# A change to a kernel

A Trainium2 kernel in raw Bass. Each change is traced through the code before it is run; then its result is given, and at the end why.

## The inputs

From the reference program:

~~~python
kernel_name = 'mk_vit_tower_cls_d4_tok_img256_r4_ffa447'
~~~

The reference program's inputs, by name, type and shape:

~~~text
x: float32 [2, 64, 128, 64]
cls_tok: float32 [1, 1, 64]
L0_tok_W: float32 [64, 1152]
L0_attn_x_mix: float32 [6, 64]
L0_attn_W_r: float32 [64, 64]
L0_attn_W_k: float32 [64, 64]
L0_attn_W_v: float32 [64, 64]
L0_attn_W_o: float32 [64, 64]
L0_attn_A_w: float32 [64, 64]
L0_attn_B_w: float32 [64, 64]
L0_attn_b_w: float32 [64]
L0_attn_A_a: float32 [64, 64]
L0_attn_B_a: float32 [64, 64]
L0_attn_b_a: float32 [64]
L0_attn_A_g: float32 [64, 128]
L0_attn_B_g: float32 [128, 64]
L0_attn_k_k: float32 [64]
L0_attn_k_a: float32 [64]
L0_attn_r_k: float32 [64]
L0_attn_gn_w: float32 [64]
L0_attn_gn_b: float32 [64]
L0_ffn_attention_mask: float32 [8, 1, 1, 1024]
L0_ffn_wr: float32 [64, 1]
L0_ffn_br: float32 [1]
L0_ffn_w1: float32 [64, 256]
L0_ffn_b1: float32 [256]
L0_ffn_w2: float32 [256, 64]
L0_ffn_b2: float32 [64]
L1_attn_Wq: float32 [64, 64]
L1_attn_bq: float32 [64]
L1_attn_Wk: float32 [64, 64]
L1_attn_bk: float32 [64]
L1_attn_Wv: float32 [64, 64]
L1_attn_bv: float32 [64]
L1_ffn_ln1_w: float32 [64]
L1_ffn_ln2_w: float32 [64]
L1_ffn_wq: float32 [64, 64]
L1_ffn_wk: float32 [32, 64]
L1_ffn_wv: float32 [32, 64]
L1_ffn_wo: float32 [64, 64]
L1_ffn_router_w: float32 [8, 64]
L1_ffn_w1: float32 [8, 170, 64]
L1_ffn_w2: float32 [8, 64, 170]
L1_ffn_w3: float32 [8, 170, 64]
L2_attn_w_qkv: float32 [192, 64]
L2_attn_w_proj: float32 [64, 64]
L2_attn_qn_w: float32 [2]
L2_attn_kn_w: float32 [2]
L2_ffn_router_w: float32 [32, 64]
L2_ffn_router_b: float32 [32]
L2_ffn_W1: float32 [32, 64, 16]
L2_ffn_b1: float32 [32, 16]
L2_ffn_W2: float32 [32, 16, 64]
L2_ffn_b2: float32 [32, 64]
L3_attn_wq: float32 [512, 65]
L3_attn_wv: float32 [512, 65]
L3_attn_wk: float32 [8, 64]
L3_attn_fanout_w: float32 [64, 65]
L3_attn_a2a: int32 [255]
L3_ffn_gate_w: float32 [64, 8]
L3_ffn_gate_b: float32 [8]
L3_ffn_w1: float32 [8, 64, 256]
L3_ffn_b1: float32 [8, 256]
L3_ffn_w2: float32 [8, 256, 64]
L3_ffn_b2: float32 [8, 64]
~~~

## The kernel

This version passes the check below. Parts that the changes do not touch are left out, as marked.

~~~python
from contextlib import ExitStack
import numpy as np
import concourse.bass as bass
from concourse import mybir
ALU = mybir.AluOpType
ACT = mybir.ActivationFunctionType
F32 = mybir.dt.float32
I32 = mybir.dt.int32
BF16 = mybir.dt.bfloat16
AX = mybir.AxisListType
B = 2
D = 64
# ... lines 13 to 16 left out
PADSEQ = P * NT
# ... lines 18 to 30 left out
        self.eng, self.sem, self.n = eng, sem, 0
# ... lines 32 to 91 left out
    c["c_half"] = np.stack([half == 0, half == 1], 1).astype(np.float32)
    win = np.zeros((128, 47), np.float32)
    win[:64, 15] = 1.0
    win[64:, 31] = 1.0
    c["c_window"] = win
    own, rows = np.zeros((128, OWN), np.float32), np.zeros((OWN, 128), np.float32)
    maxed = np.array([MAXED[4 * (r % 16) + r // 32] for r in range(128)])
    for k in range(3):
        for h in range(2):
            own[64 * h:64 * h + 64, 32 * k + h] = -1.0
            rows[32 * k + h] = maxed & (half == h)
    c["c_own"], c["c_rows"] = own, rows
    ex = np.zeros((64, 8 * 170), np.float32)
    for k in range(24):
        ex[k, (k % 8) * 170:(k % 8 + 1) * 170] = 1.0
    c["c_expand"] = ex
    return c
def bc(ap, n):
    return ap.unsqueeze(1).to_broadcast([ap.shape[0], n, ap.shape[1]])
def bcl(ap, w):
    return ap.unsqueeze(2).to_broadcast([ap.shape[0], ap.shape[1], w])
class Core:
    def __init__(self, nc, A, ctx):
        self.nc, self.A, self.ctx = nc, A, ctx
# ... lines 116 to 121 stand in the diff
        return (ctx or self.ctx).enter_context(self.nc.sbuf_tensor(name, shape, dt))
    def sem(self, name):
        self.sems.append(self.nc.alloc_semaphore(name=name))
        return self.sems[-1]
    def recycle_semaphores(self):
        with self.nc.Block() as block:
            @block.gpsimd
# ... lines 129 to 134 stand in the diff
    for g in range(NG):
        if free is not None:
            free(g)
        for j in range(3):
            ins = nc.tensor.transpose(K.ps[0:cols, g, j * rows:(j + 1) * rows], src(3 * g + j),
                                      K.ident[0:rows, 0:rows])
        ins.then_inc(done, 1)
def pair_transposes(nc, K, x, done):
    for u in range(T // 2):
        ins = nc.tensor.transpose(K.ps[:, u // 3, (u % 3) * P:(u % 3 + 1) * P],
                                  x[:, 2 * u:2 * u + 2, :].rearrange("p a b -> p (a b)"), K.ident[0:P, 0:P])
        if u % 3 == 2:
            ins.then_inc(done, 1)
def layernorm_dve(nc, dve, link, x, out, tmp, st, var_ready, std_ready, eps=1e-5):
    w = x.shape[2]
    link(nc.vector.tensor_reduce(st[:, 0, :], x, AX.X, ALU.add))
    link(nc.vector.tensor_scalar(st[:, 0, :], st[:, 0, :], 1.0 / w, None, ALU.mult))
    link(nc.vector.tensor_tensor(out, x, bcl(st[:, 0, :], w), ALU.subtract))
    link(nc.vector.tensor_tensor(tmp, out, out, ALU.mult))
    link(nc.vector.tensor_reduce(st[:, 1, :], tmp, AX.X, ALU.add))
    nc.vector.tensor_scalar(st[:, 1, :], st[:, 1, :], 1.0 / w, eps, ALU.mult, ALU.add).then_inc(var_ready, 1)
    dve.wait_ge(std_ready, 1)
    link(nc.vector.reciprocal(st[:, 3, :], st[:, 2, :]))
    link(nc.vector.tensor_tensor(out, out, bcl(st[:, 3, :], w), ALU.mult))
def root_act(nc, act, st, var_ready, std_ready, n=1):
    act.wait_ge(var_ready, n)
    nc.scalar.activation(st[:, 2, :], st[:, 1, :], ACT.Sqrt).then_inc(std_ready, 1)
class ProjectionInputs:
    LOADS = 12
    ORDER = ((0, "W_r", 0, 64), (2, "W_k", 64, 64), (3, "W_v", 128, 64), (1, "A_w", 192, 64),
             (4, "A_a", 256, 64), (5, "A_g", 320, 128))
    def __init__(self, K, ctx):
        sb = lambda n, s: K.sb("rf_" + n, s, ctx=ctx)
        self.x2, self.xc, self.tmp = sb("x2", [P, T, 128]), sb("xc", [P, T, 64]), sb("tmp", [P, NT, 64])
        self.st, self.mix = sb("st", [P, 4, T]), sb("mix", [128, 6])
        self.WA, self.BB, self.BG = sb("WA", [128, 512]), sb("BB", [128, 128]), sb("BG", [128, 64])
# ... lines 171 to 177 stand in the diff
        pool.wait_ge(self.nil, 2)
        pool.wait_ge(self.b_in, 48)
    def load(self, nc, sp, A):
        for half in range(2):
            rows = slice(64 * half, 64 * half + 64)
            for _, name, c, n in self.ORDER:
                sp.dma_start(self.WA[rows, c:c + n], A["L0_attn_" + name]).then_inc(self.w_in, 16)
            with nc.allow_non_contiguous_dma(reason="six columns"):
                sp.dma_start(self.mix[rows, :], A["L0_attn_x_mix"].rearrange("i d -> d i")).then_inc(self.mix_in, 16)
        sp.wait_ge(self.nil, 1)
        sp.dma_start(self.BB[0:64, 0:64], A["L0_attn_B_w"]).then_inc(self.b_in, 16)
        sp.dma_start(self.BB[64:128, 64:128], A["L0_attn_B_a"]).then_inc(self.b_in, 16)
        sp.dma_start(self.BG[:], A["L0_attn_B_g"]).then_inc(self.b_in, 16)
    def mixed(self, nc, dve, link):
        dve.wait_ge(self.mix_in, 32)
        link(nc.vector.tensor_scalar(self.mix[0:64, :], self.mix[0:64, :], -1.0, 1.0, ALU.mult, ALU.add))
        dve.wait_ge(self.w_in, 16 * self.LOADS)
        for i, _, c, n in self.ORDER:
            link(nc.vector.tensor_scalar(self.WA[:, c:c + n], self.WA[:, c:c + n], self.mix[:, i:i + 1], None,
                                         ALU.mult))
    def variance(self, nc, link, h, b, var_ready):
        t = slice(NT * b, NT * b + NT)
        x, st = self.xc[:, t], self.st
        link(nc.vector.tensor_reduce(st[:, 0, t], h[:, t], AX.X, ALU.add))
# ... lines 202 to 218 left out
def stage_embed(nc, K, A, R):
    with ExitStack() as ctx:
        sb = lambda n, s: K.sb("em_" + n, s, ctx=ctx)
        sem = lambda n: K.sem("em_" + n)
# ... lines 223 to 227 left out
        XT = sb("XT", [128, COLS])
        w_in, id_in, x_in, pad_ok, cls_in = (sem("w_in"), sem("id_in"), [sem("x_in0"), sem("x_in1")], sem("pad_ok"),
                                             sem("cls_in"))
        wc_ps, wc_sb = sem("wc_ps"), sem("wc_sb")
        emb_ps, emb_sb, tr_ps, edge_ok = sem("emb_ps"), sem("emb_sb"), sem("tr_ps"), sem("edge_ok")
        h_ok, chain, var_ready, std_ready = sem("h_ok"), sem("chain"), sem("var"), sem("std")
        ps = K.ps
        x = A["x"]
        with nc.Block() as block:
            @block.sync
            def _(sp):
                W = A["L0_tok_W"].rearrange("(a g) (s c) -> g s a c", g=4, c=64)
                for g in range(4):
                    for twice in range(2):
                        sp.dma_start(WS[18 * g:18 * g + 18, :, twice], W[g]).then_inc(w_in, 16)
                sp.dma_start(dft[:], A["c_dft"]).then_inc(w_in, 16)
                for b in range(2):
                    sp.dma_start(xs[0:64, b], x[b, :, 0:72, :]).then_inc(x_in[b], 16)
                    sp.dma_start(xs[64:128, b, 0:64], x[b, :, 64:128, :]).then_inc(x_in[b], 16)
                sp.dma_start(K.ident[:], A["c_ident"]).then_inc(id_in, 16)
                sp.dma_start(id2[:], A["c_ident2"]).then_inc(id_in, 16)
                for b in range(2):
                    sp.dma_start(XT[0:64, b * PADSEQ:b * PADSEQ + 1],
                                 A["cls_tok"][0, 0, :].unsqueeze(1)).then_inc(cls_in, 16)
# ... lines 252 to 258 stand in the diff
                    act.wait_ge(wc_ps, i + 1)
                    nc.scalar.copy(Wc[:, :, 32 * i:32 * i + 32].rearrange("p l o -> p o l"),
                                   ps[:, 2 + i, :].rearrange("p (o l) -> p o l", l=16)).then_inc(wc_sb, 1)
                for g in range(NG):
                    act.wait_ge(tr_ps, g + 1)
                    nc.scalar.copy(K.h[:, 3 * g:3 * g + 3, :].rearrange("p a b -> p (a b)"),
                                   ps[0:P, g % 3, 0:192]).then_inc(h_ok, 1)
                    if g == 2:
                        R.root(nc, act, 0, var_ready, std_ready)
            @block.vector
            def _(dve):
                link = Chain(dve, chain)
                for b in range(2):
                    nc.vector.memset(XT[64:128, b * PADSEQ:b * PADSEQ + 1], 0.0)
                    nc.vector.memset(XT[:, b * PADSEQ + SEQ:(b + 1) * PADSEQ], 0.0).then_inc(edge_ok, 1)
                for b in range(2):
                    dve.wait_ge(x_in[b], 32)
                    nc.vector.tensor_copy(xs[64:128, b, 64:72],
                                          xs[64:128, b, 63:64, :].to_broadcast([64, 8, 64])).then_inc(pad_ok, 1)
                for b in range(2):
                    for half in range(2):
                        dve.wait_ge(emb_ps, b + 1)
                        XV = XT[:, b * PADSEQ + 1:b * PADSEQ + SEQ].rearrange("p (v n) -> p v n", n=16)
                        nc.vector.tensor_copy(XV[:, :, 8 * half:8 * half + 8],
                                              ps[:, 4 + 2 * b + half, :].rearrange("p (n v) -> p v n", v=64)
                                              ).then_inc(emb_sb, 1)
                    if b == 0:
                        R.mixed(nc, dve, link)
                        dve.wait_ge(h_ok, 3)
                        R.variance(nc, link, K.h, 0, var_ready)
                    else:
                        link(R.normed(nc, dve, link, 0, std_ready))
# ... lines 291 to 327 left out
def stage_rwkv(nc, K, A):
    outer = ExitStack()
    with outer:
        sb = lambda n, s: K.sb("rw_" + n, s, ctx=outer)
# ... lines 332 to 335 left out
        with ExitStack() as front:
            R = ProjectionInputs(K, front)
            stage_embed(nc, K, A, R)
            rwkv_projections(nc, K, A, TM, pre, R)
# ... lines 340 to 350 left out
def rwkv_projections(nc, K, A, TM, pre, R):
    with ExitStack() as ctx:
        sb = lambda n, s: K.sb("rp_" + n, s, ctx=ctx)
        sem = lambda n: K.sem("rp_" + n)
        ps = K.ps
        WA, BB, BG, S, x2 = R.WA, R.BB, R.BG, R.S, R.x2
# ... lines 357 to 365 left out
        with nc.Block() as block:
# ... lines 367 to 375 left out
            def _(dve):
                link = Chain(dve, chain)
                R.variance(nc, link, K.h, 1, var_ready)
                R.normed(nc, dve, link, 1, std_ready).then_inc(x_ready, 1)
# ... lines 380 to 395 left out
            def _(act):
# ... lines 397 to 400 left out
                R.root(nc, act, 1, var_ready, std_ready)
# ... lines 402 to 454 left out
def rwkv_scaled(nc, K, A, TM, QT, BK, Y, bonus, F, pre):
    with ExitStack() as ctx:
        sb = lambda n, s: K.sb("rs_" + n, s, ctx=ctx)
        sem = lambda n: K.sem("rs_" + n)
        ps, ident = K.ps, K.ident
# ... lines 460 to 480 left out
        with nc.Block() as block:
# ... lines 482 to 522 left out
                act.wait_ge(cum_ps, 3)
                nc.scalar.activation(three(E3), ps[0:P, 3:6, 0:384], ACT.Exp).then_inc(e_ok, 1)
                act.wait_ge(cum_ps, 6)
                nc.scalar.activation(three(E1), ps[0:P, 0:3, 0:384], ACT.Exp).then_inc(e_ok, 1)
                nc.scalar.activation(three(E2), ps[0:P, 0:3, 0:384], ACT.Exp, scale=-1.0).then_inc(e_ok, 1)
                act.wait_ge(scaled, 1)
                nc.scalar.copy(KK2[:, :, 1], KK).then_inc(kk_twice, 1)
                act.wait_ge(scaled, 2)
                nc.scalar.copy(Rt2[:, :, 1], Rt).then_inc(r_twice, 1)
                for t in range(T):
                    act.wait_ge(tr_ps, t + 1)
                    nc.scalar.copy(flat(QT[:, t]), ps[:, t % 4, 0:GRP]).then_inc(tr_sb, 1)
                nc.scalar.activation(Y[:, :, 64:128], KK, ACT.Identity, scale=-1.0)
                act.wait_ge(f_sum, 1)
                nc.scalar.activation(F[:], F[:], ACT.Exp).then_inc(f_ok, 1)
            @block.tensor
            def _(pe):
                pe.wait_ge(c_in, 112)
                pe.wait_ge(gated, 1)
                for m in (1, 0):
                    for q in range(3):
                        nc.tensor.matmul(ps[0:P, 3 * m + q, 0:384], rel[:, m, :], TM[:, 6 * q:6 * q + 6, W_],
                                         start=True, stop=True).then_inc(cum_ps, 1)
                for c in range(NT):
                    for b in range(2):
# ... lines 548 to 553 stand in the diff
                for t in range(T):
                    if t >= 4:
                        pe.wait_ge(tr_sb, t - 3)
                    for j, src in enumerate((KK2, Rt2, BK)):
                        ins = nc.tensor.transpose(ps[:, t % 4, j * P:(j + 1) * P], flat(src[:, t]), ident[0:P, 0:P])
                    ins.then_inc(tr_ps, 1)
def rwkv_chunks(nc, K, A, TM, QT, Bt, Kt, Y, F, O, pre):
    with ExitStack() as ctx:
        sb = lambda n, s: K.sb("rc_" + n, s, ctx=ctx)
        ps, ident = K.ps, K.ident
        sem = lambda n: K.sem("rc_" + n)
        M4 = sb("M4", [P, T, 4, P])
        XF = sb("XF", [P, T, P])
        mask4, half, c_in = pre["mask4"], pre["half"], pre["chunks_in"]
        sub, eye = half[:, 6], half[:, 7]
        by_ps, by_sb = sem("bv_ps"), sem("bv_sb")
        flat = lambda a: a.rearrange("p a b -> p (a b)")
        LOW, HIGH, HB = slice(0, 64), slice(64, P), P - 64
        with ExitStack() as inner:
            si = lambda n, s: K.sb("rc_" + n, s, ctx=inner)
            XC = si("XC", [P, T, 2, 64])
            NL = si("NL", [P, 2, T, 64])
            T1 = si("T1", [P, NT, 2, 64])
            qk_ps, m_ok, xs_ok, x0, nl_ok, pch = (sem("qk_ps"), sem("m_ok"), sem("xs_ok"), sem("x0"), sem("nl"),
                                                  sem("pool_chain"))
# ... lines 579 to 582 left out
            with nc.Block() as block:
                @block.tensor
                def _(pe):
                    for t in range(T):
                        if t >= 4:
                            pe.wait_ge(m_ok, t - 3)
                        bank = 2 * (t % 4)
                        for k in range(2):
                            h = slice(64 * k, 64 * k + 64)
                            nc.tensor.matmul(ps[0:P, bank + k, 0:2 * P], QT[h, t, 2, :], flat(QT[h, t, 0:2, :]),
                                             start=True, stop=True)
                        nc.tensor.matmul(ps[0:P, bank, 2 * P:3 * P], QT[0:64, t, 0, :], QT[0:64, t, 2, :],
# ... lines 595 to 653 left out
                def _(dve):
                    tt = nc.vector.tensor_tensor
                    dve.wait_ge(c_in, 32)
                    for t in range(T):
                        dve.wait_ge(qk_ps, t + 1)
                        bank = 2 * (t % 4)
                        tt(M4[:, t].rearrange("p (a b) c -> p a (b c)", a=2), ps[0:P, bank:bank + 2, 0:2 * P],
                           mask4[:].rearrange("p (a b) c -> p a (b c)", a=2), ALU.mult)
                        tt(XC[LOW, t, 0, :], ps[LOW, bank, 228:292], sub[LOW], ALU.mult)
                        tt(XC[HIGH, t, 0, 0:HB], ps[HIGH, bank, 292:292 + HB], sub[HIGH, 0:HB],
# ... lines 664 to 829 left out
        sb = lambda n, s: K.sb("ro_" + n, s, ctx=ctx)
        sem = lambda n: K.sem("ro_" + n)
        ps = K.ps
# ... lines 833 to 884 left out
class LinearInputs:
    H, LOADS = 8, 14
    def __init__(self, K, ctx):
        sb = lambda n, s: K.sb("li_" + n, s, ctx=ctx)
# ... lines 889 to 892 left out
    def fill(self, nc, pool):
        for k, (a, v) in enumerate(((self.wb[:], 0.0), (self.lone[:], 0.0), (self.WT[:], 0.0), (self.lone[0:1], 1.0))):
            if k:
                pool.wait_ge(self.nil, k)
            nc.gpsimd.memset(a, v).then_inc(self.nil, 1)
# ... lines 898 to 908 left out
        I = LinearInputs(K, ctx)
        depths(nc, K, A, I)
        linear_attention(nc, K, A, I)
def depths(nc, K, A, I):
# ... lines 913 to 916 left out
    with ExitStack() as ctx:
        sb = lambda n, s: K.sb("md_" + n, s, ctx=ctx)
        sem = lambda n: K.sem("md_" + n)
        ps = K.ps
# ... lines 921 to 923 left out
        before = sb("before", [P, P])
# ... lines 925 to 941 left out
        with nc.Block() as block:
# ... lines 943 to 956 left out
            def _(pool):
                nc.gpsimd.memset(ones[:], 1.0).then_inc(ones_ok, 1)
                I.fill(nc, pool)
# ... lines 960 to 1029 left out
            def _(pe):
# ... lines 1031 to 1055 left out
                        ins = nc.tensor.matmul(ps[:, HID_BANK[n] + h, 0:GRP], w1[r, m * 128:m * 128 + 128],
                                               XT[r, g * GRP:(g + 1) * GRP], start=True, stop=True)
                    ins.then_inc(hid_ps, 1)
                for g in range(3):
                    pe.wait_ge(hid_sb, max(4, 2 * g + 2))
                    for k in range(2):
                        for h in range(2):
                            ins = nc.tensor.matmul(ps[64 * h:64 * h + 64, 2 + g, 0:GRP], w2[:, k],
                                                   HT[:, k, h, g * GRP:(g + 1) * GRP], start=k == 0, stop=k == 1,
                                                   skip_group_check=True)
                    ins.then_inc(y_ps, 1)
                for u in range(PAIRS):
                    if u % 3 == 0:
                        pe.wait_ge(y_sb, u // 3 + 1)
                    ins = nc.tensor.transpose(ps[0:P, 5 + u // 3, (u % 3) * 128:(u % 3 + 1) * 128],
                                              YT[:, u * P:(u + 1) * P], K.ident[:])
                    if u % 3 == 2:
                        ins.then_inc(back_ps, 1)
                pe.wait_ge(ones_ok, 1)
                for t in range(T):
                    b, j = t // NT, t % NT
                    if j == 0:
                        pe.wait_ge(pool_ok, POOLED * (b + 1))
                    for i in range(POOLED):
# ... lines 1080 to 1085 stand in the diff
    PART = (slice(0, EARLY), slice(EARLY, NT))
    with ExitStack() as ctx:
        sb = lambda n, s: K.sb("la_" + n, s, ctx=ctx)
        sem = lambda n: K.sem("la_" + n)
        ps = K.ps
        xn, tmp, st = sb("xn", [P, T, 64]), sb("tmp", [P, T, 64]), sb("st", [P, 4, T])
        x2 = sb("x2", [P, NT, B, 64])
        Win, WT, wb, lone, bmask, fold = I.Win, I.WT, I.wb, I.lone, I.bmask, I.fold
        XT = sb("XT", [128, PADSEQ])
        XE = sb("XE", [128, 128])
        q = sb("q", [128, NT, 128])
        k = sb("k", [128, H, 128])
        v1 = sb("v1", [128, H, 129])
        edge = sb("edge", [128, 2, 128])
        qs = sb("qs", [128, 3, NT * H])
        kmT = sb("kmT", [128, H])
        ones8 = sb("ones8", [H, 128])
        gm, ke, ee, e2 = sb("gm", [H, 16]), sb("ke", [H, 16]), sb("ee", [H, 16]), sb("e2", [H, 2, 128])
        ve = sb("ve", [H, 17])
        D, L = sb("D", [H, 128]), sb("L", [H, 128])
        G, R = sb("G", [128, H, 128]), sb("R", [128, H, 17])
        rsum = sb("rsum", [128, 1])
        cx = sb("cx", [128, B, H, 8])
        blk = sb("blk", [P, NT, 128])
# ... lines 1110 to 1113 left out
        ones_ok, xe_ok, q_ps, q_sb, e_ps, e_sb = (sem("ones_ok"), sem("xe_ok"), sem("q_ps"), sem("q_sb"),
                                                  sem("e_ps"), sem("e_sb"))
# ... lines 1116 to 1127 left out
        with nc.Block() as block:
# ... lines 1129 to 1156 left out
            def _(dve):
# ... lines 1158 to 1180 left out
                for a in range(2):
                    dve.wait_ge(q_sb, (1, 3)[a])
# ... lines 1183 to 1191 left out
                dve.wait_ge(e_sb, 1)
# ... lines 1193 to 1216 left out
                for i in range(3):
# ... lines 1218 to 1222 left out
                    nc.vector.tensor_copy(R[:, s, 16], gram[:, :, 128])
                    nc.vector.tensor_reduce(R[:, s, 0:16], G[:, s].rearrange("p g (h x) -> p g x h", x=16), AX.X,
# ... lines 1225 to 1239 left out
            def _(act):
# ... lines 1241 to 1249 left out
                for i in range(2):
                    act.wait_ge(q_ps, i + 1)
                    nc.scalar.copy(q[:, 4 * i:4 * i + 4].rearrange("p i c -> p (i c)"), ps[:, 6 + i, :]).then_inc(q_sb, 1)
                act.wait_ge(e_ps, 1)
                nc.scalar.copy(q[:, 8], ps[:, 0, 0:128]).then_inc(q_sb, 1)
                nc.scalar.copy(edge[:].rearrange("p a c -> p (a c)"), ps[:, 0, 128:384]).then_inc(e_sb, 1)
# ... lines 1256 to 1275 left out
            def _(pe):
# ... lines 1277 to 1282 left out
                def bias_q(bank):
                    nc.tensor.matmul(ps[:, bank, :].rearrange("p (i c) -> p i c", i=4), lone[:], bc(wb[:, 0], 4),
                                     start=True, stop=False, skip_group_check=True)
                def bias_kv(bank):
                    nc.tensor.matmul(ps[:, bank, :].rearrange("p (g c) -> p g c", g=2), lone[:],
                                     bc(wb[:, 1:3].rearrange("p a c -> p (a c)"), 2), start=True, stop=False,
                                     skip_group_check=True)
                for bank in (6, 7):
                    bias_q(bank)
                for bank in (1, 2):
                    bias_kv(bank)
# ... lines 1294 to 1305 left out
                                           skip_group_check=True)
                    if i % 4 == 3:
                        ins.then_inc(q_ps, 1)
                nc.tensor.matmul(ps[:, 0, 0:384], lone[:], wb[:].rearrange("p a c -> p (a c)"), start=True, stop=False,
                                 skip_group_check=True)
                pe.wait_ge(xe_ok, 1)
                nc.tensor.matmul(ps[:, 0, 0:384], XE[:], WT[:].rearrange("p a c -> p (a c)"), start=False, stop=True,
                                 skip_group_check=True).then_inc(e_ps, 1)
                bias_kv(4)
                for g in range(H):
                    o = ps[:, 1 + g // 2, (g % 2) * 256:(g % 2) * 256 + 256].rearrange("p (a c) -> p a c", a=2)
                    for late, h0, h1 in ((0, g, H), (1, 0, g)):
                        if h1 > h0:
                            c0 = 128 * g + late
                            ins = nc.tensor.matmul(o[:, :, 16 * h0:16 * h1], XT[:, c0:c0 + 128],
                                                   WT[:, 1:3, 16 * h0:16 * h1], start=False, stop=True,
                                                   skip_group_check=True)
                    if g % 2:
                        ins.then_inc(kv_ps, 1)
                for g in range(H):
                    if g % 2 == 0:
                        pe.wait_ge(k_sb, g // 2 + 1)
                    if g == 4:
                        pe.wait_ge(q_sb, 1)
# ... lines 1330 to 1340 stand in the diff
                    if g == 0:
                        pe.wait_ge(v_sb, 4)
                    ins = nc.tensor.matmul(ps[:, 1 + g // 3, (g % 3) * 129:(g % 3) * 129 + 129], k[:, g], v1[:, g],
                                           start=True, stop=True)
                    if g in (2, 5, 7):
                        ins.then_inc(gr_ps, 1)
                pe.wait_ge(l_ok, 1)
                nc.tensor.matmul(ps[:, 4, 0:17], L[:], ve[:], start=True, stop=False)
                for g in range(H):
                    if g % 3 == 0:
                        pe.wait_ge(r_ok, g // 3 + 1)
                    ins = nc.tensor.matmul(ps[:, 4, 0:17], fold[:, 112 - 16 * g:240 - 16 * g], R[:, g],
                                           start=False, stop=(g == H - 1))
                ins.then_inc(cx_ps, 1)
                pe.wait_ge(loaded, 16 * H)
                pe.wait_ge(e_sb, 1)
                for i in range(NT):
                    ins = nc.tensor.transpose(ps[:, QT_BANKS[i // 3], (i % 3) * P:(i % 3 + 1) * P], blk[:, i],
                                              K.ident[0:P, 0:P])
                    if i % 3 == 2:
                        ins.then_inc(qt_ps, 1)
                pe.wait_ge(cx_ok, B)
                for g in range(3):
                    pe.wait_ge(qt_sb, g + 1)
# ... lines 1365 to 1422 left out
def gqa_prepare(nc, K, A, x2, Q6, QT, KT, V1, WoT, W):
    with ExitStack() as ctx:
        sb = lambda n, s, dt=F32: K.sb("ga_" + n, s, dt, ctx=ctx)
        sem = lambda n: K.sem("ga_" + n)
        ps = K.ps
# ... lines 1428 to 1441 left out
        qkv_ps, qkv_sb, z_ok, q6_ok, k6_ok, t_ps, t_act, t_dve = (
            sem("qkv_ps"), sem("qkv_sb"), sem("zeros"), sem("q6_ok"), sem("k6_ok"), sem("t_ps"), sem("t_act"),
# ... lines 1444 to 1446 left out
        with nc.Block() as block:
# ... lines 1448 to 1487 left out
            def _(dve):
# ... lines 1489 to 1501 left out
                dve.wait_ge(qkv_sb, T // 2)
# ... lines 1503 to 1528 left out
            def _(act):
# ... lines 1530 to 1540 left out
                for u in range(T // 2):
                    act.wait_ge(qkv_ps, u + 1)
                    nc.scalar.copy(qkv[:, 2 * u:2 * u + 2].rearrange("p a b -> p (a b)"),
                                   ps[0:P, 3 + u % 4, 0:256]).then_inc(qkv_sb, 1)
# ... lines 1545 to 1551 left out
            def _(pe):
# ... lines 1553 to 1559 left out
                for u in range(T // 2):
                    pe.wait_ge(tr_sb, u // 3 + 1)
                    if u >= 4:
                        pe.wait_ge(qkv_sb, u - 3)
                    nc.tensor.matmul(ps[0:P, 3 + u % 4, 0:256], XT[:, u // 3, (u % 3) * P:(u % 3 + 1) * P],
                                     WT[:].rearrange("p k o -> p (k o)"), start=True, stop=True).then_inc(qkv_ps, 1)
                pe.wait_ge(qkv_sb, T // 2)
# ... lines 1567 to 1577 left out
def gqa_maxima(nc, K, A, Q6, QT, KT, W):
    NH = 4
    with ExitStack() as ctx:
        sb = lambda n, s, dt=F32: K.sb("gm_" + n, s, dt, ctx=ctx)
        sem = lambda n: K.sem("gm_" + n)
        ps = K.ps
# ... lines 1584 to 1602 left out
        with nc.Block() as block:
# ... lines 1604 to 1639 left out
            def _(act):
                act.wait_ge(W.rows_in, 64)
                for m in range(WSTEPS):
                    bank = 6 + m % 2
                    act.wait_ge(W.turned, m + 1)
                    if m < 3:
                        w = min(512, W.HID - 512 * m)
                        ins = nc.scalar.activation(W.w13[:, 512 * m:512 * m + w], ps[:, bank, 0:w], ACT.Copy,
                                                   scale=W.lnc[:, 0:1])
                    elif m == 3:
                        ins = nc.scalar.copy(W.w2T[:, 0:8].rearrange("p a b -> p (a b)"), ps[:, bank, :])
                    else:
                        nc.scalar.copy(W.w2T[:, 8:10].rearrange("p a b -> p (a b)"), ps[:, bank, 0:128])
                        nc.scalar.copy(W.w2T[0:W.rows[-1], 10], ps[0:W.rows[-1], bank, 128:192])
                        ins = nc.scalar.activation(W.rT[:], ps[:, bank, 192:200], ACT.Copy, scale=W.lnc[:, 0:1])
# ... lines 1655 to 1661 left out
            def _(pe):
                def turn_weights(m):
                    bank = 6 + m % 2
# ... lines 1665 to 1668 left out
                    if m < 3:
                        for k in range(4):
                            c = 4 * m + k
                            if c < W.NCH:
                                r = W.rows[c]
                                ins = nc.tensor.transpose(ps[:, bank, 128 * k:128 * k + r], W.win[0:r, c],
                                                          K.ident[0:r, 0:r])
                    else:
                        for c in range(8) if m == 3 else range(8, W.NCH):
                            r = W.rows[c]
                            ins = nc.tensor.transpose(ps[0:r, bank, 64 * (c % 8):64 * (c % 8) + 64],
                                                      W.w2in[:, 128 * c:128 * c + r], K.ident[0:64, 0:64])
                        if m == 4:
                            ins = nc.tensor.transpose(ps[:, bank, 192:200], W.rin[:].rearrange("p a b -> p (a b)"),
# ... lines 1683 to 1707 left out
def gqa_attend(nc, K, A, QT, KT, V1, WoT, x2):
# ... lines 1709 to 1719 left out
    with ExitStack() as ctx:
        sb = lambda n, s, dt=F32: K.sb("gt_" + n, s, dt, ctx=ctx)
        sem = lambda n: K.sem("gt_" + n)
        ps = K.ps
# ... lines 1724 to 1731 left out
        with nc.Block() as block:
            @block.gpsimd
            def _(pool):
                for n, (b, c, j, hp) in enumerate(units):
                    if j >= 3 * c:
                        pool.wait_ge(exp_ok, n + 1)
                        d = PT[:, n % 4, :, 0:P]
                        nc.gpsimd.affine_select(out=d, in_=d, compare_op=ALU.is_ge, fill=0.0, base=0,
# ... lines 1740 to 1826 left out
def moe_top2(nc, K, A, x2, W):
    NE, HID, NCH, rows = W.NE, W.HID, W.NCH, W.rows
    KW = 64
    with ExitStack() as ctx:
        sb = lambda n, s, dt=F32: K.sb("mt_" + n, s, dt, ctx=ctx)
        sem = lambda n: K.sem("mt_" + n)
        ps = K.ps
# ... lines 1834 to 1845 left out
        H = sb("H", [128, 4, GRP])
# ... lines 1847 to 2023 left out
        sb = lambda n, s, dt=F32: K.sb("pa_" + n, s, dt, ctx=ctx)
# ... lines 2025 to 2034 left out
def pairs_prepare(nc, K, A, Q12, K12, V1, qk, wpT):
    with ExitStack() as ctx:
        sb = lambda n, s, dt=F32: K.sb("pp_" + n, s, dt, ctx=ctx)
        sem = lambda n: K.sem("pp_" + n)
        ps = K.ps
# ... lines 2040 to 2052 left out
        qkv_ps, qkv_sb, ones_ok, zero_ok, m_ok, r_ok = (sem("qkv_ps"), sem("qkv_sb"), sem("ones"), sem("zeros"),
                                                        sem("m_ok"), sem("r_ok"))
        hi_ok, rest_ok, mid_ok = sem("hi_ok"), sem("rest_ok"), sem("mid_ok")
# ... lines 2056 to 2059 left out
        with nc.Block() as block:
# ... lines 2061 to 2071 left out
            def _(dve):
# ... lines 2073 to 2077 left out
                def means(c):
                    t, n = GROUPS[c]
                    g = slice(t, t + n)
                    dve.wait_ge(qkv_sb, 3 * c + 3)
# ... lines 2082 to 2085 left out
                def scale(c):
# ... lines 2087 to 2099 left out
                    nc.vector.tensor_copy(slot(K12, t, n, 0), half(qk, t, n, 64)).then_inc(hi_ok, 1)
                    dve.wait_ge(hi_ok, c + 1)
# ... lines 2102 to 2119 left out
            def _(act):
# ... lines 2121 to 2140 left out
                for u in range(9):
# ... lines 2142 to 2145 left out
                    nc.scalar.copy(qk[:, 2 * u:2 * u + 2, :], both[:, :, 0:128]).then_inc(qkv_sb, 1)
# ... lines 2147 to 2154 left out
                    nc.scalar.copy(slot(K12, t, n, 1), half(sq, t, n, 64)).then_inc(mid_ok, 1)
                    nc.scalar.copy(slot(Q12, t, n, 3), half(sq, t, n, 0))
                    nc.scalar.copy(slot(K12, t, n, 3), half(sq, t, n, 64))
                    for k in (1, 4):
                        nc.scalar.copy(slot(Q12, t, n, k), slot(Q12, t, n, 0))
                    for k in (2, 5):
                        nc.scalar.copy(slot(K12, t, n, k), slot(K12, t, n, 0))
            @block.tensor
            def _(pe):
                pe.wait_ge(c_in, 64)
                for i in range(3):
                    nc.tensor.transpose(ps[0:64, 7, 64 * i:64 * i + 64], W3[:, i], K.ident[0:64, 0:64])
                nc.tensor.transpose(ps[0:64, 7, 192:256], wp[:], K.ident[0:64, 0:64]).then_inc(wt_ps, 1)
                pe.wait_ge(x_ok, 1)
                transposes(nc, K, lambda t: xn[:, t], P, 64, tr_ps)
                pe.wait_ge(wt_sb, 2)
                for u in range(9):
                    if u < 8:
                        pe.wait_ge(tr_sb, ((u // 4) * PADSEQ + 256 * (u % 4) + 255) // GRP + 1)
                    else:
                        pe.wait_ge(last_sb, 1)
                        pe.wait_ge(qkv_sb, 1)
                    for i in range(2):
                        c0 = (u // 4) * PADSEQ + (2 * (u % 4) + i) * 128
# ... lines 2179 to 2184 stand in the diff
    steps = [[(0, 0, 0, 0, 512)],
             [(0, 1, 0, 128, 384), (0, 3, 384, 384, 128)],
             [(0, 2, 0, 256, 256), (1, 6, 256, 256, 256)]]
    steps += [[(1, j, 0, 0, 512)] for j in range(5)]
    steps += [[(1, 5, 0, 128, 384), (1, 7, 384, 384, 128)]]
    per = len(steps)
    diag = {0: (0,), 1: (0, 384), 2: (0, 256), 7: (0,), 8: (0, 384)}
    RING = 4
    N = BH * per
    TURNS = {0: ("q", 0), 1: ("q", 1), 2: ("k", 0), 3: ("k", 1), 4: ("y", 0), 5: ("y", 1), 6: ("y", 2)}
    YTILES = ((0, 3), (3, 6), (6, 8))
    LAST_STEP = 4 * per + 8
    def turns_at(n):
        bh, s = n // per, n % per
        found = []
        if s in TURNS:
            which, i = TURNS[s]
            owner = bh - 1 if which == "y" else bh + 1
            if 0 <= owner < BH:
                found.append((owner, which, i))
        if n == LAST_STEP:
            found.append((0, "last", 0))
        return found
    FIRST = [(0, which, i) for which in "qk" for i in range(2)]
# ... lines 2209 to 2212 left out
    with ExitStack() as ctx:
        sb = lambda n, s, dt=F32: K.sb("pt_" + n, s, dt, ctx=ctx)
        sem = lambda n: K.sem("pt_" + n)
        ps = K.ps
# ... lines 2217 to 2230 left out
        with nc.Block() as block:
# ... lines 2232 to 2235 left out
            def _(dve):
# ... lines 2237 to 2281 left out
                for n in range(N + per):
# ... lines 2283 to 2292 left out
                    if n < N and s in diag:
                        dve.wait_ge(exp_ok, 2 * n + 2)
                        for c0 in diag[s]:
                            d = PT[:, n % RING, :, c0:c0 + 128]
# ... lines 2297 to 2387 left out
def pairs_project(nc, K, A, Yt, YL, wpT):
    with ExitStack() as ctx:
        sb = lambda n, s, dt=F32: K.sb("po_" + n, s, dt, ctx=ctx)
        sem = lambda n: K.sem("po_" + n)
        ps = K.ps
# ... lines 2393 to 2395 left out
        with nc.Block() as block:
            @block.tensor
            def _(pe):
# ... lines 2399 to 2408 left out
                for g in range(NG):
                    pe.wait_ge(yt_sb, (1, 2, 2, 3, 4, 4)[g])
                    for j in range(3):
                        c0 = (3 * g + j) * P
                        ins = nc.tensor.matmul(ps[0:P, (5 + g) % 8, j * 64:(j + 1) * 64], flat[:, c0:c0 + P], wpT[:],
# ... lines 2414 to 2429 left out
def stage_switch(nc, K, A, D):
# ... lines 2431 to 2436 left out
    with ExitStack() as ctx:
        sb = lambda n, s, dt=F32: K.sb("sw_" + n, s, dt, ctx=ctx)
        sem = lambda n: K.sem("sw_" + n)
        ps = K.ps
# ... lines 2441 to 2447 left out
        H, OT = sb("H", [128, RING, GRP]), sb("OT", [128, 2, GRP])
# ... lines 2449 to 2456 left out
        with nc.Block() as block:
# ... lines 2458 to 2472 left out
            def _(pool):
# ... lines 2474 to 2482 left out
                D.fill(nc, pool)
# ... lines 2484 to 2549 left out
                    act.wait_ge(dn_ps, (g + 1) * NCH)
                    act.wait_ge(bk_ok, g) if g else None
                    nc.scalar.copy(OT[:, g % 2], ps[:, 4 + g % 2, 0:GRP]).then_inc(dn_sb, 1)
                for g in range(NG):
                    for c in range(0, NCH, 2):
                        n = g * NCH + c
                        act.wait_ge(up_ps, n + 1)
                        if n >= RING:
                            act.wait_ge(dn_ps, n - RING + 1)
                        nc.scalar.activation(H[:, n % RING], ps[:, n % 4, 0:GRP], ACT.Relu).then_inc(re_act, 1)
                    if g:
                        out(g - 1)
                out(NG - 1)
                D.evict(nc, act, ps)
            @block.tensor
            def _(pe):
                transposes(nc, K, lambda t: K.h[:, t], P, 64, tr_ps)
                pe.wait_ge(r_ok, 1)
                nc.tensor.transpose(ps[0:64, 6, 0:E], rin[:], K.ident[0:E, 0:E]).then_inc(rw_ps, 1)
                pe.wait_ge(rw_sb, 1)
                for p in range(PARTS):
                    pe.wait_ge(tr_sb, NG if p == 2 else 2 * p + 2)
                    for i in range(SIX):
                        t = SIX * p + i
                        ins = nc.tensor.matmul(ps[0:P, LBANK[p], i * E:(i + 1) * E], XT[0:64, t * P:(t + 1) * P], rwT[:],
# ... lines 2575 to 2580 stand in the diff
                                                  K.ident[0:P, 0:P])
                    ins.then_inc(xo_ps, 1)
                pe.wait_ge(w1_ok, 1)
                def down(n):
                    g, c = n // NCH, n % NCH
                    pe.wait_ge(re_dve if n % 2 else re_act, n // 2 + 1)
                    if c == 0:
                        pe.wait_ge(xo_sb, NG)
                    if c == 0 and g >= 2:
                        pe.wait_ge(dn_sb, g - 1)
                    o = ps[64 * (c % 2):64 * (c % 2) + 64, 4 + g % 2, 0:GRP]
                    if c == 0:
                        nc.tensor.matmul(o, b2[:], XT[:, g * GRP:(g + 1) * GRP], start=True, stop=False)
                    nc.tensor.matmul(o, W2[:, c], H[:, n % RING], start=(c == 1), stop=(c >= NCH - 2)).then_inc(dn_ps, 1)
                def turn(g):
                    pe.wait_ge(dn_sb, g + 1)
                    if g >= 2:
                        pe.wait_ge(bk_ok, g - 1)
                    for j in range(3):
                        ins = nc.tensor.matmul(ps[0:P, 6 + g % 2, 64 * j:64 * j + 64],
                                               OT[:, g % 2, j * P:(j + 1) * P], eye2[:], start=True, stop=True)
                    ins.then_inc(bk_ps, 1)
                for n in range(N + 2):
                    if n < N:
                        g, c = n // NCH, n % NCH
# ... lines 2606 to 2618 left out
class CapacityInputs:
    E, FF, HALF, PARTS_ = 8, 256, 4, 3
    def __init__(self, nc, K, ctx):
        sb = lambda n, s, dt=F32: K.sb("ci_" + n, s, dt, ctx=ctx)
# ... lines 2623 to 2660 left out
    def fill(self, nc, pool):
        nc.gpsimd.memset(self.zero[:], 0.0).then_inc(self.zero_ok, 1)
        pool.wait_ge(self.zero_ok, 1)
        nc.gpsimd.memset(self.onesP[:], 1.0).then_inc(self.filled, 1)
        for k, v in enumerate((1e4, -1e4, 0.0)):
            pool.wait_ge(self.filled, k + 1)
            nc.gpsimd.memset(self.cst[:, k], v).then_inc(self.filled, 1)
def stage_capacity(nc, K, A, C):
# ... lines 2669 to 2673 left out
    with ExitStack() as ctx:
        sb = lambda n, s, dt=F32: K.sb("cp_" + n, s, dt, ctx=ctx)
        sem = lambda n: K.sem("cp_" + n)
        ps = K.ps
# ... lines 2678 to 2685 left out
        H = sb("H", [128, 2 * HALF, 2, SLOTS])
# ... lines 2687 to 2979 left out
class DistanceInputs:
    def __init__(self, K, ctx):
        sb = lambda n, s, dt=F32: K.sb("dw_" + n, s, dt, ctx=ctx)
# ... lines 2983 to 3020 left out
    def fill(self, nc, pool):
        nc.gpsimd.memset(self.af[:], -1.0).then_inc(self.filled, 1)
        pool.wait_ge(self.filled, 1)
        nc.gpsimd.memset(self.cf[:], -1.0).then_inc(self.filled, 1)
        pool.wait_ge(self.filled, 2)
        nc.gpsimd.memset(self.XD[64:65], 1.0).then_inc(self.filled, 1)
        pool.wait_ge(self.filled, 3)
        nc.gpsimd.memset(self.XD[64:65, :, 3, 111:128:16], 0.0).then_inc(self.filled, 1)
        pool.wait_ge(self.filled, 4)
        nc.gpsimd.memset(self.f2[:], 0.0).then_inc(self.filled, 1)
        pool.wait_ge(self.filled, 5)
        nc.gpsimd.memset(self.lone[:], 1.0).then_inc(self.filled, 1)
        pool.wait_ge(self.filled, 6)
        pool.wait_ge(self.in_, 16 * self.LOADS)
        nc.gpsimd.tensor_copy(self.half8[:].rearrange("p (a h) -> p a h", h=2), bc(self.half[:], 4)
                              ).then_inc(self.filled, 1)
        pool.wait_ge(self.filled, 7)
        nc.gpsimd.tensor_copy(self.rows[:], self.rows32[:]).then_inc(self.filled, 1)
        for b in range(B):
            pool.wait_ge(self.filled, 8 + b)
            nc.gpsimd.tensor_copy(self.VR[:, b, :, :, 64], bc(self.half8[:], 4)).then_inc(self.filled, 1)
# ... lines 3042 to 3093 left out
        sb = lambda n, s, dt=F32: K.sb("ds_" + n, s, dt, ctx=ctx)
# ... lines 3095 to 3099 left out
def distance_attend(nc, K, A, D, xn, rstd, acc):
# ... lines 3101 to 3121 left out
    with ExitStack() as ctx:
        sb = lambda n, s, dt=F32: K.sb("da_" + n, s, dt, ctx=ctx)
        sem = lambda n: K.sem("da_" + n)
        ps = K.ps
# ... lines 3126 to 3136 left out
        g_ps, xg_ok, t_ps, x_ok, nx_ok, q_ps, q_sb = (sem("g_ps"), sem("xg_ok"), sem("t_ps"), sem("x_ok"),
                                                      sem("nx_ok"), sem("q_ps"), sem("q_sb"))
# ... lines 3139 to 3143 left out
        pairs_of = lambda bank: ps[:, bank, :].rearrange("p (a t) -> p a t", a=2)
        with nc.Block() as block:
            @block.vector
            def _(dve):
                link = Chain(dve, chain)
                tt = nc.vector.tensor_tensor
                def query(b, hp, o):
                    nc.vector.tensor_scalar(QH[:, b, hp], o, D.wrec[:, hp:hp + 1], D.bq[:, hp:hp + 1], ALU.mult,
                                            ALU.add).then_inc(q_sb, 1)
# ... lines 3153 to 3211 left out
                dve.wait_ge(q_sb, 4)
                for j, (b, s) in enumerate(units):
                    n = step_of[j]
                    if by[j] == "D":
                        if made["D"][j] == made["D"][half0]:
                            dve.wait_ge(q_sb, 8)
# ... lines 3218 to 3235 left out
            def _(act):
# ... lines 3237 to 3249 left out
                act.wait_ge(q_sb, 4)
# ... lines 3251 to 3253 left out
                for j, (b, s) in enumerate(units):
                    n = step_of[j]
                    if j == half0:
                        act.wait_ge(q_sb, 8)
# ... lines 3258 to 3291 left out
            def _(pe):
# ... lines 3293 to 3304 left out
                def extra(x):
                    kind, j = EXTRAS[x][0], int(EXTRAS[x][1])
                    if x < 2:
                        pe.wait_ge(q_sb, 4)
                    elif EXTRAS[x - 2][0] == "Q":
                        pe.wait_ge(q_sb, 4 + 2 * int(EXTRAS[x - 2][1]) + 2)
                    elif EXTRAS[x - 2][0] == "S":
                        pe.wait_ge(s_sb, int(EXTRAS[x - 2][1]) + 1)
                    else:
                        pe.wait_ge(v_sb, int(EXTRAS[x - 2][1]) + 1)
                    if kind == "Q":
                        for a in range(2):
                            hp = 2 * j + a
                            ins = nc.tensor.matmul(pairs_of(2 + x % 2)[:, a], D.WqT[0:64, 128 * hp:128 * hp + 128],
                                                   XG[0:64, 1], start=True, stop=True)
                    elif kind == "S":
                        if j == 0:
                            pe.wait_ge(D.scaled, 4)
                        for a in range(2):
                            hp = 2 * (j % 2) + a
                            ins = nc.tensor.matmul(pairs_of(2 + x % 2)[0:OWN, a], D.own[:, hp], QH[:, j // 2, hp],
                                                   start=True, stop=True)
                    else:
                        pe.wait_ge(xd_ok, 2)
                        ins = nc.tensor.matmul(ps[:, 2 + x % 2, :], D.XD[:, j // 4, j % 4], D.WvT[:],
                                               start=True, stop=True)
                    ins.then_inc(x_ps, 1)
                pe.wait_ge(D.selected, NT + 2)
                for c in range(2):
                    for i in range(NT):
# ... lines 3335 to 3346 stand in the diff
                    ins = nc.tensor.matmul(pairs_of(2 + hp // 2)[:, hp % 2], D.WqT[0:64, 128 * hp:128 * hp + 128],
                                           XG[0:64, 0], start=True, stop=True)
                    if hp % 2:
                        ins.then_inc(q_ps, 1)
                pe.wait_ge(D.scaled, 4)
                pe.wait_ge(q_sb, 4)
                for n, (b, k, m) in enumerate(steps):
                    e = 4 * b + k
                    if m == 0 and e >= 2:
                        pe.wait_ge(exp_ok, e - 1)
                    if m == 0:
                        if e == 0:
                            pe.wait_ge(nil_ok, 1)
                        else:
                            pe.wait_ge(own_ok, b + 1)
                        offsets(e, True)
                    pe.wait_ge(ad_dve, made["D"][first[n + 1]])
                    pe.wait_ge(ad_act, made["A"][first[n + 1]])
                    for hp in range(4):
                        for j in range(first[n], first[n + 1]):
                            q = j - first[n]
                            o = ps[32 * q:32 * q + 32, 4 * (e % 2) + hp // 2, SELP * (hp % 2):SELP * (hp % 2) + SELP]
                            ins = nc.tensor.matmul(o, D.win[:, int(by[j] == "D"), hp, 15 - m:47 - m], AD[:, j % RING, hp],
                                                   start=False, stop=False, skip_group_check=True)
                    if n == 22:
# ... lines 3372 to 3376 left out
                    if n in WEIGH:
                        hp = WEIGH[n]
                        if hp == 0:
                            pe.wait_ge(exp_ok, 4)
                            pe.wait_ge(v_sb, 8)
                            pe.wait_ge(q_sb, 8)
# ... lines 3383 to 3397 left out
def distance_output(nc, K, A, xn, rstd, D, acc, C):
    with ExitStack() as ctx:
        sb = lambda n, s, dt=F32: K.sb("dq_" + n, s, dt, ctx=ctx)
        sem = lambda n: K.sem("dq_" + n)
        ps = K.ps
# ... lines 3403 to 3409 left out
        with nc.Block() as block:
            @block.gpsimd
            def _(pool):
                C.fill(nc, pool)
# ... lines 3414 to 3468 left out
        K = Core(nc, A, ctx)
# ... lines 3470 to 3497 left out
~~~

## The check

Each version is built for the chip and then run in the instruction-level simulator with its race detector on. The run must end, and the outputs must be finite and agree with the reference within bounds. A version can fail by a data race, a semaphore race, a deadlock, NaN or inf, wrong values, a read of memory that it has not written, or a refusal by the build. The simulator fills memory that was never written with NaN and refuses most reads of bytes that still belong to an earlier tile.

## Change 1, to the kernel above

~~~diff
--- before.py
+++ after.py
@@ -116,6 +116,7 @@
         self.ps = ctx.enter_context(nc.psum_tensor("ps", [128, 8, 512], F32))
         self.h = self.sb("h", [P, T, D])
         self.ident = self.sb("ident", [128, 128])
+        self.idle = self.sb("idle", [128, 512], BF16)
         self.written = nc.alloc_semaphore(name="out_written")
         self.sems = []
     def sb(self, name, shape, dt=F32, ctx=None):
@@ -129,6 +130,9 @@
             def _(pool):
                 self.nc.clear_and_free_semaphores(self.sems)
         self.sems = []
+def unread(nc, K, bank, n, c0=0):
+    for _ in range(n):
+        nc.tensor.matmul(K.ps[:, bank, c0:512], K.idle[:, 0:128], K.idle[:, c0:512], start=True, stop=True)
 def row(ap, n):
     return ap.unsqueeze(0).to_broadcast([n, ap.shape[0]])
 def transposes(nc, K, src, rows, cols, done, free=None):
@@ -171,7 +175,10 @@
         self.S = sb("S", [128, 2, PADSEQ + 1])
         self.w_in, self.mix_in, self.b_in, self.nil = (K.sem("rf_w_in"), K.sem("rf_mix_in"), K.sem("rf_b_in"),
                                                        K.sem("rf_nil"))
-    def fill(self, nc, pool):
+        self.idle_ok = K.sem("rf_idle")
+    def fill(self, nc, pool, idle):
+        nc.gpsimd.memset(idle, 1.0).then_inc(self.idle_ok, 1)
+        pool.wait_ge(self.idle_ok, 1)
         nc.gpsimd.memset(self.BB[:], 0.0).then_inc(self.nil, 1)
         pool.wait_ge(self.nil, 1)
         nc.gpsimd.memset(self.S[64:128, :, 0:1], 0.0).then_inc(self.nil, 1)
@@ -252,7 +259,7 @@
                 R.load(nc, sp, A)
             @block.gpsimd
             def _(pool):
-                R.fill(nc, pool)
+                R.fill(nc, pool, K.idle[:])
             @block.scalar
             def _(act):
                 for i in range(2):
@@ -548,6 +555,7 @@
                         ins = nc.tensor.matmul(ps[64 * b:64 * b + 64, 6, 2 * c:2 * c + 2], TM[:, b * NT + c, W_],
                                                sums[:], start=True, stop=True)
                 ins.then_inc(lm_ps, 1)
+                unread(nc, K, 7, 32)
                 pe.wait_ge(kk_twice, 1)
                 pe.wait_ge(r_twice, 1)
                 pe.wait_ge(scaled, 4)
@@ -1080,6 +1088,7 @@
                         ins = nc.tensor.matmul(ps[0:P, 1, t:t + 1], mask[:, b * POOLED + i, j * P:(j + 1) * P], ones[:],
                                                start=i == 0, stop=i == POOLED - 1)
                 ins.then_inc(sum_ps, 1)
+                unread(nc, K, 4, 10)
 def linear_attention(nc, K, A, I):
     H = I.H
     EARLY = 4
@@ -1330,11 +1339,16 @@
                     ins = nc.tensor.transpose(ps[:, 5 + g // 4, (g % 4) * 128:(g % 4) * 128 + 128], k[:, g], K.ident[:])
                     if g % 4 == 3:
                         ins.then_inc(kt_ps, 1)
+                pe.wait_ge(q_sb, 2)
+                pe.wait_ge(e_sb, 1)
+                unread(nc, K, 0, 12)
                 pe.wait_ge(km_ok, 2)
-                pe.wait_ge(q_sb, 2)
                 nc.tensor.transpose(ps[0:H, 7, 0:128], kmT[:], K.ident[:]).then_inc(km_ps, 1)
+                pe.wait_ge(e_sb, 1)
+                unread(nc, K, 0, 4)
                 pe.wait_ge(d_ok, 1)
                 nc.tensor.matmul(ps[:, 7, 128:256], ones8[:], D[:], start=True, stop=True).then_inc(mb_ps, 1)
+                unread(nc, K, 0, 6)
                 for g in range(H):
                     if g % 4 == 0:
                         pe.wait_ge(ke_ok, g // 4 + 1)
@@ -2179,6 +2193,9 @@
                         ins = nc.tensor.matmul(ps[:, (6 + u) % 8, 192 * i:192 * i + 192],
                                                XT[:, c0:c0 + 128] if u < 8 else XL[:, i], WT[:], start=True, stop=True)
                     ins.then_inc(qkv_ps, 1)
+                pe.wait_ge(qkv_sb, 9)
+                pe.wait_ge(hi_ok, 2)
+                unread(nc, K, 7, 24)
 def pairs_attend(nc, K, A, Q12, K12, V1, qk, Yt, YL):
     SCALE = float(np.float32(1.0 / np.sqrt(2)))
     BH = 16
@@ -2575,6 +2592,8 @@
                                                start=True, stop=True)
                     ins.then_inc(lg_ps, 1)
                 for g in range(NG):
+                    if g % 2 == 0 and g:
+                        unread(nc, K, g, 5)
                     pe.wait_ge(one_ok, g // 2 + 1)
                     for i in range(3):
                         ins = nc.tensor.transpose(ps[0:XR, g, i * P:(i + 1) * P], xo[:, 3 * g + i, :],
@@ -3335,12 +3354,14 @@
                         ins = nc.tensor.matmul(ps[:, 2 + c, 0:128], D.Sel[:, i, 128 * c:128 * c + 128],
                                                K.h[:, i:T:NT, :], start=(i == 0), stop=(i == NT - 1))
                 ins.then_inc(g_ps, 1)
+                unread(nc, K, 0, 14)
                 pe.wait_ge(xg_ok, 1)
                 for c in range(2):
                     for b in range(B):
                         ins = nc.tensor.transpose(ps[:, 6, SELP * b + 128 * c:SELP * b + 128 * c + 128],
                                                   xg2[:, B * c + b].rearrange("p i d -> p (i d)"), K.ident[:])
                 ins.then_inc(t_ps, 1)
+                unread(nc, K, 0, 5)
                 pe.wait_ge(x_ok, 1)
                 pe.wait_ge(D.w_sb, 5)
                 for hp in range(4):
~~~

### Trace

1. Inventory, in diff order.
 - Core gains `idle`, [128, 512] BF16, 1024 bytes per partition, for the whole kernel.
 - `unread` issues n matmuls into `K.ps[:, bank, c0:512]` with start=True, stop=True, reading `K.idle`.
 - `fill` gets semaphore `rf_idle`, a memset of `idle`, and a wait; the call passes `K.idle[:]`.
 - rwkv_scaled: bank 7, 32 times. depths: bank 4, 10 times.
 - linear_attention: bank 0, 12, 4 and 6 times; the q_sb wait moves up; e_sb waits are added.
 - pairs_prepare: waits qkv_sb 9 and hi_ok 2, then bank 7, 24 times.
 - stage_switch: bank g, 5 times, for g = 2 and 4. distance_attend: bank 0, 14 and 5 times.

2. Is the matmul legal? The stationary operand is `K.idle[:, 0:128]`, 128 by 128 BF16. The moving one is 128 by 512 and the output is 128 by 512 F32. That is 2048 bytes, exactly one bank, which the Trainium skill's PSUM page allows. Both inputs are in SBUF with one dtype. All values are 1.0, so each product is 128, finite. start=True overwrites, so no stale PSUM is added.

3. Who writes `idle`, and before which read? `nc.gpsimd.memset(idle, 1.0).then_inc(self.idle_ok, 1)` covers all 512 columns in the embed Block. The first reader is PE in rwkv_scaled, a later Block, after rwkv_projections has also run its own Block. The embed block's end orders the write. `idle` comes from Core's own context, so no stage tile reuses its bytes.

4. Does the fill change disturb `nil`? The pool waits on idle_ok 1, which its only increment meets. Then BB's memset gives nil 1 and S's gives nil 2, as before. SP's `wait_ge(self.nil, 1)` and the pool's `wait_ge(self.nil, 2)` keep their meaning. `K.sem` registers the new semaphore for recycling. Only one call of this `fill` is printed, and it is updated.

5. rwkv_scaled, bank 7. The printed PE program of this Block writes banks 3 to 5 and 0 to 2 for cum, bank 6 for lm, and `t % 4` for transposes. Nothing here produces bank 7, and the printed ACT reads are of banks 0 to 5. The next PE instructions wait on kk_twice, r_twice and scaled, whose producers need cum_ps rather than anything after the unread loop. The loop has no wait, so no cycle arises.

6. depths, bank 4. The y matmuls write `2 + g`, with g = 2 landing in bank 4. Does its evacuation finish first? The pair loop waits `y_sb, u // 3 + 1`; at u = 0 that is 1, at u = 4 still 1 from u = 3, and at u = 6 it is 3. So all three y reads precede the unread loop. The back transposes use 5, 6 and 7, and the sums use bank 1, so pending readers lie elsewhere. The hidden banks are a left-out constant, but y's own write to bank 4 had to follow any hidden read there, through hid_sb 6.

7. linear_attention, bank 0. ACT reads it twice after e_ps: `q[:, 8]` with q_sb (total 3), then `edge` with e_sb. PE waits e_sb 1. Is the q[:, 8] read also complete? ACT is strict FIFO by the Trainium skill's TensorE page, and the edge copy is later on that queue, so its completion covers the earlier read. The printed Block has no other producer of data in bank 0 between e_ps and this point.
 Can the wait deadlock? e_ps is incremented long before on PE, and ACT's two q copies need only q_ps 1 and 2, also earlier. The moved `q_sb, 2` still stands ahead of the bank 7 write of kmT. The second e_sb wait is already met.
 The 4 and 6 repeats rewrite bank 0 while DVE works on bank 7, which is a different bank. Later bank 0 users on PE come behind them in program order, and those that keep data must write it afterwards.

8. pairs_prepare, bank 7. For `(6 + u) % 8`, u = 0 gives 6, u = 1 gives 7, u = 5 gives 3, and u = 8 gives 6 again. So bank 7 holds u = 1 plus the early weight transposes, consumed by wt_sb 2. ACT increments qkv_sb once per u, reaching 9 at u = 8. The V copy stands in left-out lines; the printed qk copy is the last PSUM copy in its iteration.
 hi_ok rises once per scale(c) on DVE, and the code itself waits `hi_ok, c + 1`. The groups need qkv_sb 3, 6 and 9, so value 2 is reachable. Nothing on DVE or ACT needs a PE increment after u = 8, hence no cycle.

9. stage_switch, banks 2 and 4. At g = 2 the unread goes before `one_ok, 2`, having passed one_ok 1; at g = 4 it precedes `one_ok, 3`. Could those banks still be read? The input transposes filled banks 0 to 5, and p = 2 waited tr_sb NG = 6, so their evacuation is finished. The logits sit in `LBANK[p]`, whose values are left out. If LBANK[2] were 4 or LBANK[1] were 2, the unread would overwrite logits before their one_ok, a real race. The old guards permit that placement but do not show it: p = 2 could equally be in 5, 6 or 7. The xo transposes g = 0, 1 are in banks 0 and 1, and g = 2, 3 in 2 and 3, so ACT or DVE readers of xo are not in bank g yet. Bank g is then overwritten by the real transposes, each with its own data. This place stays open only in the unseen constant.

10. distance_attend, bank 0. Gathers use 2 and 3, t uses 6, and q uses 2 and 3. Bank 0 first matters at e = 0, in `offsets(e, True)` after nil_ok. Is nil_ok a memset of PSUM that the unread could hit? The accumulating matmuls use start=False, and the offsets call with True opens the bank, which makes a zeroed PSUM pointless; nil_ok for e = 0 against own_ok for the others fits a zero operand in SBUF. The call itself is left out. Since the opener comes later on PE, the 128s from unread are cleared from the sum. The earlier `D.selected` reads concern previous work; no printed reader of bank 0 is live here.

11. Space grows by 1 KiB per partition. The total cannot be formed from the printed lines, and the printed large tiles, such as M4 at about 32 KiB, do not suggest a full memory.

12. Weighing. Every printed unread target is free by a wait or by bank choice. The riskiest new access is the write to bank g in stage_switch ahead of its one_ok wait; tr_sb NG closes the transpose readers, while LBANK is unseen. Next is bank 0 in linear_attention, closed by `pe.wait_ge(e_sb, 1)`. The forecast is a pass, with a PSUM data race as the alternative.

Verdict before the run: it passes the check (chance of passing: 77 in 100).

### Result

The version passed the check. It also gave the right result on a Trainium2 chip.

## Why change 1 passed

A near version failed with a data race:

~~~text
PsumBankConflict: PSUM bank conflict (core 0): DVE READ(ps) and the earlier PE WRITE(ps) both use PSUM bank 7, partitions 0-31, and nothing orders them: the earlier instruction is PE instruction #1316 and engine DVE is only synchronized with PE instructions through #1311.
Prior Instruction I-3247 :  PE Matmult out=[dt.float32@ps_set+3840:[[4096, 128], [1, 256]]] in=[dt.bfloat16@idle_set+256:[[512, 128], [1, 256]], dt.bfloat16@idle_set:[[512, 128], [1, 128]]] start_tensor_calc=True stop_tensor_calc=True tile_size=(128, 128) tile_position=(0, 0) 
[cut]
~~~

From that version to this one:

~~~diff
--- before.py
+++ after.py
@@ -1341,11 +1341,13 @@
                         ins.then_inc(kt_ps, 1)
                 pe.wait_ge(q_sb, 2)
-                unread(nc, K, 7, 12)
+                pe.wait_ge(e_sb, 1)
+                unread(nc, K, 0, 12)
                 pe.wait_ge(km_ok, 2)
                 nc.tensor.transpose(ps[0:H, 7, 0:128], kmT[:], K.ident[:]).then_inc(km_ps, 1)
-                unread(nc, K, 7, 5, 256)
+                pe.wait_ge(e_sb, 1)
+                unread(nc, K, 0, 4)
                 pe.wait_ge(d_ok, 1)
                 nc.tensor.matmul(ps[:, 7, 128:256], ones8[:], D[:], start=True, stop=True).then_inc(mb_ps, 1)
-                unread(nc, K, 7, 10, 256)
+                unread(nc, K, 0, 6)
                 for g in range(H):
                     if g % 4 == 0:
~~~

The place that could break most easily is `linear_attention`, where the unread matmuls run beside DVE. PE transposes `kmT` into `ps[0:H, 7, 0:128]`, signals `km_ps`, and in the near version at once ran `unread(nc, K, 7, 5, 256)`.

The message fits that call. The offset 3840 is 7*512 + 256, so the write covers columns 256 to 511 of bank 7. DVE is synchronized through PE #1311 and the conflicting write is #1316, five instructions later. So #1311 is likely the transpose, #1316 the last of the five, and the DVE access the read of its result; that reader is not printed. Disjoint columns give no protection. The deciding rule, that a bank and quadrant may not be shared by two engines at once, is in the message and in the Trainium skill's PSUM page.

This version writes bank 0 instead. Its last printed readers are the ACT copies into `q[:, 8]` and `edge`. The `edge` copy increments `e_sb`, and ACT is strict FIFO, so `pe.wait_ge(e_sb, 1)` covers both. The DVE read of bank 7 then meets no unread write. The near version on a chip: not run.

The trace in hindsight. Step 7 decided it: bank 0 is free after `e_sb`, and the repeats stay off the bank 7 that the `km_ps` reader uses.

Step 6 is false at "at u = 4 still 1 from u = 3": the wait runs only when `u % 3 == 0`, and at u = 3 it asks for `y_sb` 2. The conclusion stands through the wait for 3 at u = 6.

Steps 8, 9 and 10 rest partly on left-out lines: the V copy, `LBANK`, and `nil_ok` with `offsets`. The pass settles that the checker meets no conflict in those places; it does not give their values. Step 12 ranked `stage_switch` riskiest, while the near run's fault was in `linear_attention`.

To carry over. When filler matmuls are added after a signal that releases a DVE or ACT read of PSUM, check that they target another bank or quadrant than that read or come after a wait for it, since other columns of the same bank and quadrant still conflict, and that a wait or a Block's end covers the last reader of the bank chosen.
